# A change to a kernel

A Trainium2 kernel in raw Bass. Each change is traced through the code before it is run; then its result is given, and at the end why.

## The inputs

The reference program's inputs, by name, type and shape:

~~~text
x: float32 [3125, 128]
src: int32 [50000]
dst: int32 [50000]
edge_attr_4: float32 [50000, 4]
L0_gnn_enc_W: float32 [4, 128]
L0_gnn_enc_b: float32 [128]
L0_gnn_eW1: float32 [384, 256]
L0_gnn_eb1: float32 [256]
L0_gnn_eW2: float32 [256, 128]
L0_gnn_eb2: float32 [128]
L0_gnn_eg: float32 [128]
L0_gnn_ebeta: float32 [128]
L0_gnn_nW1: float32 [256, 256]
L0_gnn_nb1: float32 [256]
L0_gnn_nW2: float32 [256, 128]
L0_gnn_nb2: float32 [128]
L0_gnn_ng: float32 [128]
L0_gnn_nbeta: float32 [128]
~~~

## The kernel

This version passes the check below. Parts that the changes do not touch are left out, as marked.

~~~python
from contextlib import ExitStack
import concourse.bass as bass
from concourse import mybir
F32, F16, F8, I32 = mybir.dt.float32, mybir.dt.float16, mybir.dt.float8e4, mybir.dt.int32
ALU = mybir.AluOpType
ACT = mybir.ActivationFunctionType
AX = mybir.AxisListType
ds = bass.ds
P = 128
N, E = 3125, 50000
D, H, RAW, STEPS, EPS = 128, 256, 4, 4, 1e-5
TPG = 4
GE = TPG * P
G1 = -(-E // GE)
# ... lines 15 to 19 left out
CH = 5
# ... lines 21 to 23 left out
R = 4
R8 = 8
LAG = 4
# ... lines 27 to 33 left out
NEWTON = 3
NEWTON_OPS = 2 + 3 * NEWTON
def build_program(nc, x_in, src_in, dst_in, attr_in, enc_W, enc_b, eW1, eb1, eW2, eb2, eg, ebeta,
                  nW1, nb1, nW2, nb2, ng, nbeta, out):
    ctx = ExitStack()
    with ctx:
# ... lines 40 to 185 left out
        psum = ctx.enter_context(nc.psum_tensor("psum", [P, 8, 512], F32))
# ... lines 187 to 192 left out
        def nothing(*unused):
# ... lines 194 to 205 left out
        ND = Sems("node")
# ... lines 207 to 213 left out
        def newton(dve, v, y, tmp, chain, base, a=0, b=NEWTON_OPS):
# ... lines 215 to 277 left out
        def general_sp(sp):
# ... lines 279 to 289 left out
            sp.dma_start(g_all, records.rearrange("(g e) w -> g e w", e=GE)).then_inc(GS("back"), 16)
# ... lines 291 to 335 left out
        def setup_dve(dve):
# ... lines 337 to 372 left out
            done(dve.scalar_tensor_tensor(red[0:G1, 12:13], part_iota[0:G1, :], float(G1 - LAG - 4), red[0:G1, 12:13], ALU.is_ge, ALU.mult))
# ... lines 374 to 458 left out
        def general_dve(dve):
# ... lines 460 to 498 left out
            dve.wait_ge(GS("back"), 16)
# ... lines 500 to 530 left out
        class Groups:
            U = R
            def __init__(self, S, lo, hi):
                self.S, self.lo, self.hi = S, lo, hi
            def loop(self, eng, body, back, ahead):
                U = self.U
                start, end = self.lo // U, -(-(self.hi + back) // U)
                first = -(-(self.lo + back) // U)
                last = (self.hi - U - ahead) // U + 1
                if last <= first:
                    first = last = end
                for i in range(start, first):
                    body(i)
                if last > first:
                    with eng.Fori(first, last) as i:
                        body(i)
                for i in range(last, end):
                    body(i)
            def has(self, i, off):
                return not isinstance(i, int) or self.lo <= self.U * i + off < self.hi
            def runs(self, i, j):
                return not isinstance(i, int) or self.U * i + j >= self.lo
# ... lines 553 to 762 left out
        class Edge(Groups):
            U = R8
            def __init__(self, S, lo, hi, wide, per_step):
                super().__init__(S, lo, hi)
                self.wide, self.per_step = wide, per_step
            def last_step(self, s):
                return isinstance(s, int) and s == STEPS - 1
            def ring(self, s, i, off, r=R):
                return s * len(range(off % r, self.per_step, r)) + i * (self.U // r) + off // r + 1
# ... lines 772 to 776 left out
            def gathered_dyn(self, s, i, off):
                return self.rows_sem(off), self.gathered(s, off % R) + 16 * TPG * (i * (self.U // R) + off // R)
            def rows_sem(self, off):
                return self.S(f"rows{off % R}" if self.lo == 0 else f"extra_rows{off % R}")
            def newton_base(self, s, i, off):
                return (s * (self.per_step // 2) + i * (self.U // 2) + off // 2) * NEWTON_OPS
            def sp(self, sp, s):
# ... lines 784 to 814 left out
                for g in range(self.lo - 3, self.hi + LAG + 3):
                    load(g + 3)
                    load_sum(g - LAG)
                    store(g - LAG - 3)
# ... lines 819 to 822 left out
                sp.wait_ge(S("added"), c(self.hi - 1))
                fence(sp)
            def fast_sp(self, sp, s, tables_or_result):
# ... lines 826 to 862 left out
                for g in range(G1 + LAG + 6):
# ... lines 864 to 868 left out
                    if 0 <= g - LAG - 3 < G1:
                        load_sum(g - LAG - 3)
                    if 0 <= g - LAG - 6 < G1 and s < STEPS - 1:
                        store(g - LAG - 6)
# ... lines 873 to 877 left out
            def pool(self, pool, s):
                S = self.S
                if s and not self.wide:
# ... lines 881 to 893 left out
            def pe_parts(self, pe, s):
                S, U = self.S, self.U
                c = lambda i, off: s * self.per_step + U * i + off + 1
# ... lines 897 to 908 left out
                def hidden(i, off):
# ... lines 910 to 916 left out
                    if self.wide:
# ... lines 918 to 944 left out
                    if not self.has(i, off):
                        return
                    k2 = off % 2
                    if self.has(i, off - 2):
                        pe.wait_ge(S("gu"), c(i, off - 2))
                    pe.matmul(ps_v(k2), ones16[:, :], v_bias[:, :], start=True, stop=False, skip_group_check=True)
                    pe.wait_ge(S("hl"), c(i, off))
                    for t in range(TPG):
                        for half in range(2):
                            for h, w in ((hh, w2_hi), (hh, w2_lo), (hl, w2_hi)):
                                x = pe.matmul(ps_v(k2)[:, t * P:(t + 1) * P], h[k2][:, half, t * P:(t + 1) * P], w[:, half, :],
                                              start=False, stop=half == 1 and h is hl, skip_group_check=True)
                    x.then_inc(S("v"), 1)
                def node_sums(i, off):
                    if not self.has(i, off):
                        return
                    k = off % R
                    pe.wait_ge(S("el"), c(i, off))
                    if self.has(i, off - 1):
                        pe.wait_ge(S("added"), c(i, off - 1))
                    pe.wait_ge(S(f"oh{k}"), 16 * self.ring(s, i, off))
                    fence(pe)
                    for t in range(TPG):
                        for p in range(2):
                            x = pe.matmul(ps_a[:, 0:P], st_out[k][:, t, p * D:(p + 1) * D], oh[k][:, t * P:(t + 1) * P],
                                          start=t == 0 and p == 0, stop=t == TPG - 1 and p == 1, skip_group_check=True)
                    x.then_inc(S("sum"), 1)
                return turn, hidden, output, node_sums
            def pe(self, pe, s):
                turn, hidden, output, node_sums = self.pe_parts(pe, s)
                turn(0, self.lo)
                turn(0, self.lo + 1)
                def body(i):
                    for j in range(self.U):
                        hidden(i, j)
                        if self.runs(i, j):
                            turn(i, j + 2)
                        output(i, j - 1)
                        node_sums(i, j - LAG - 3)
                self.loop(pe, body, back=LAG + 3, ahead=2)
            def fast_pe(self, pe, s, node):
                turn, hidden, output, node_sums = self.pe_parts(pe, s)
                node_hidden, node_output, node_tables_of = node.pe_parts(pe, s)
                if s:
                    pe.wait_ge(ND("plo"), NT * s)
                turn(0, 0)
                turn(0, 1)
                for g in range(G1):
                    hidden(0, g)
                    turn(0, g + 2)
                    output(0, g - 1)
                    node_sums(0, g - LAG - 3)
                output(0, G1 - 1)
                node_sums(0, G1 - 7)
                node_hidden(0)
                node_sums(0, G1 - 6)
                node_hidden(1)
                node_sums(0, G1 - 5)
                pe.wait_ge(self.S("gu"), s * G1 + G1)
                node_output(0, nothing)
# ... lines 1005 to 1022 stand in the diff
                S, U = self.S, self.U
                c = lambda i, off: s * self.per_step + U * i + off + 1
                def silu(i, off):
                    if not self.has(i, off):
                        return
                    k2 = off % 2
                    act.wait_ge(S("h"), c(i, off))
                    if self.has(i, off - 2):
                        act.wait_ge(S("v"), c(i, off - 2))
                    act.activation(hh[k2], ps_h(k2), ACT.Silu).then_inc(S("hh"), 1)
                    act.activation(ps_h(k2), ps_h(k2), ACT.Silu).then_inc(S("h32"), 1)
                def squares(i, off):
                    if not self.has(i, off):
                        return
                    k2, pair = off % 2, off // 2 % 2
                    act.wait_ge(S("v"), c(i, off))
                    if self.has(i, off - 2):
                        act.wait_ge(S("sq"), c(i, off - 2))
                    if off % 2 == 0 and self.has(i, off - 4):
                        act.wait_ge(S("newton"), self.newton_base(s, i, off - 4) + NEWTON_OPS)
                    for t in range(TPG):
                        n = TPG * k2 + t
                        x = act.activation(sq[k2][:, t * P:(t + 1) * P], ps_v(k2)[:, t * P:(t + 1) * P], ACT.Square,
                                           accum_out=nv[pair][:, n:n + 1])
                    x.then_inc(S("sq"), 1)
                def turned(i, off):
                    if not self.has(i, off):
                        return
                    k2 = off % 2
                    act.wait_ge(S("transposed"), c(i, off))
                    if self.has(i, off - 2):
                        act.wait_ge(S("h"), c(i, off - 2))
                    act.copy(eT[k2].rearrange("p k e -> p (k e)"), ps_t[:, :]).then_inc(S("eT"), 1)
                def high(i, off):
                    if not self.has(i, off):
                        return
                    k = off % R
                    act.wait_ge(S("new"), c(i, off))
                    if self.has(i, off - R):
                        act.wait_ge(S("sum"), c(i, off - R))
                        if not self.last_step(s):
                            act.wait_ge(S(f"out{k}"), 16 * self.ring(s, i, off - R))
                    elif not self.wide and s:
                        act.wait_ge(S(f"out{k}"), 16 * self.ring(s - 1, 0, max(x for x in range(G1) if x % R == k)))
                    act.copy(st_out[k][:, :, 0:D], e_new[k].rearrange("p (t f) -> p t f", t=TPG)).then_inc(S("eh"), 1)
                return silu, turned, squares, high
            def act(self, act, s):
                silu, turned, squares, high = self.act_parts(act, s)
                turned(0, self.lo)
                turned(0, self.lo + 1)
                def body(i):
                    for j in range(self.U):
                        silu(i, j)
                        if self.runs(i, j):
                            turned(i, j + 2)
                        squares(i, j - 1)
                        high(i, j - LAG - 1)
                self.loop(act, body, back=LAG + 1, ahead=2)
            def fast_act(self, act, s, node):
                silu, turned, squares, high = self.act_parts(act, s)
                node_hidden, node_output, node_tables_of = node.act_parts(act, s)
                turned(0, 0)
                turned(0, 1)
                for g in range(G1):
                    silu(0, g)
                    turned(0, g + 2)
                    squares(0, g - 1)
                    high(0, g - LAG - 1)
                squares(0, G1 - 1)
                high(0, G1 - 5)
                node_hidden(0)
                high(0, G1 - 4)
                node_hidden(1)
                high(0, G1 - 3)
                node_output(0, nothing)
                high(0, G1 - 2)
# ... lines 1099 to 1115 stand in the diff
                    if not self.has(i, off):
                        return
                    k2 = off % 2
                    dve.wait_ge(S("hh"), c(i, off))
                    dve.wait_ge(S("h32"), c(i, off))
                    if self.has(i, off - 2):
                        dve.wait_ge(S("v"), c(i, off - 2))
                    dve.scalar_tensor_tensor(hl[k2], ps_h(k2), 1.0, hh[k2], ALU.mult, ALU.subtract).then_inc(S("hl"), 1)
                def gains(i, off):
                    if not self.has(i, off):
                        return
                    k, k2 = off % R, off % 2
                    dve.wait_ge(S("sq"), c(i, off))
                    if self.has(i, off - R):
                        dve.wait_ge(S("scaled"), c(i, off - R))
                    dve.tensor_tensor(gu[k].rearrange("p (t f) -> p t f", t=TPG), ps_v(k2).rearrange("p (t f) -> p t f", t=TPG),
                                      g_row[:, :].unsqueeze(1).to_broadcast([P, TPG, D]), ALU.mult).then_inc(S("gu"), 1)
                def root(i, off, a, b):
                    off = off // 2 * 2
                    if not self.has(i, off):
                        return
                    pair = off // 2 % 2
                    if a == 0:
                        dve.wait_ge(S("sq"), c(i, off + 1))
                        if self.has(i, off - 4):
                            dve.wait_ge(S("scaled"), c(i, off - 3))
                    newton(dve, nv[pair], rs[pair], nt[pair], S("newton"), self.newton_base(s, i, off), a, b)
                def scale(i, off, t):
                    if not self.has(i, off):
                        return
                    k, k8, pair, n = off % R, off % R8, off // 2 % 2, TPG * (off % 2) + t
                    if t == 0:
                        dve.wait_ge(S("newton"), self.newton_base(s, i, off) + NEWTON_OPS)
                        dve.wait_ge(S("gu"), c(i, off))
                        dve.wait_ge(S(f"st{k8}"), 16 * self.ring(s, i, off, R8))
                        if self.has(i, off - R):
                            dve.wait_ge(S("el"), c(i, off - R))
                    x = dve.scalar_tensor_tensor(e_new[k][:, t * P:(t + 1) * P], gu[k][:, t * P:(t + 1) * P],
                                                 rs[pair][:, n:n + 1], st_in[k8][:, t, D:2 * D], ALU.mult, ALU.add)
                    if t == TPG - 1:
                        x.then_inc(S("scaled"), 1)
                def add_old(i, off):
                    if not self.has(i, off):
                        return
                    k, k8 = off % R, off % R8
                    dve.wait_ge(S("scaled"), c(i, off))
                    e3 = e_new[k].rearrange("p (t f) -> p t f", t=TPG)
                    dve.scalar_tensor_tensor(e3, e3, 1.0, st_in[k8][:, :, 0:D], ALU.mult, ALU.add).then_inc(S("new"), 1)
                def low_new(i, off):
                    if not self.has(i, off):
                        return
                    k = off % R
                    dve.wait_ge(S("eh"), c(i, off))
                    dve.scalar_tensor_tensor(st_out[k][:, :, D:2 * D], e_new[k].rearrange("p (t f) -> p t f", t=TPG), 1.0,
                                             st_out[k][:, :, 0:D], ALU.mult, ALU.subtract).then_inc(S("el"), 1)
                def window(i, off):
                    if self.has(i, off):
                        return dve.value_load(win[0:1, ds(U * i + off, 1)], min_val=0, max_val=N - P)
                def add_window(i, off, w):
                    if not self.has(i, off):
                        return
                    if self.has(i, off - 1):
# ... lines 1178 to 1214 stand in the diff
        def ps_n(c, j):
            return psum[:, j % 2, 0:HALF]
        def ps_u(t):
            return psum[:, 4 + t // 4, (t % 4) * P:(t % 4) * P + P]
        def ps_p(t):
            return psum[:, (2, 6, 7)[t % 3], :]
        class Node:
            def __init__(self, S, update, tables, final):
                self.S, self.update, self.tables, self.final = S, update, tables, final
            def counts(self, s, c):
                return s * NCH + c, s * NCH + c
            def schedule(self, hidden, output, tables):
                hidden(0)
                for c in range(NCH):
                    if c + 1 < NCH:
                        hidden(c + 1)
                    output(c, lambda: tables(c - 1) if c else None)
                tables(NCH - 1)
            def pe(self, pe, s):
                self.schedule(*self.pe_parts(pe, s))
            def act(self, act, s):
                self.schedule(*self.act_parts(act, s))
            def sp(self, sp, s):
                S = self.S
                if self.tables:
                    for c in range(NCH):
                        _, b = self.counts(s, c)
                        for t in range(CH):
                            sp.wait_ge(S("plo"), CH * b + t + 1)
                            fence(sp)
                            sp.dma_start(node_tables[:, c * CW + t * P:c * CW + (t + 1) * P, :].rearrange("k n e -> n k e"),
                                         pq[t].rearrange("p k s e -> p k (s e)")).then_inc(S(f"tab{t}"), 16)
                    for t in range(CH):
                        sp.wait_ge(S(f"tab{t}"), 16 * (self.counts(s, 0)[1] + NCH))
                        fence(sp)
                if self.final:
                    for c in range(NCH):
                        sp.wait_ge(S("fin"), c + 1)
                        whole = min((c + 1) * CH, N // P) - c * CH
                        sp.dma_start(out[c * CW:c * CW + whole * P, :].rearrange("(t p) f -> p t f", p=P),
                                     xf[c % 2][:, 0:whole, :]).then_inc(S(f"xst{c % 2}"), 16)
                        if whole < CH:
                            sp.dma_start(out[N // P * P:N, :], xf[c % 2][0:N % P, whole, :]).then_inc(S("xlast"), 16)
                    sp.wait_ge(S("xst0"), 48)
                    sp.wait_ge(S("xst1"), 32)
                    sp.wait_ge(S("xlast"), 16)
            def pe_parts(self, pe, s):
                S = self.S
                def hidden(c):
                    if not self.update:
                        return
                    a, _ = self.counts(s, c)
                    for j, (half, m) in enumerate(QUARTERS):
                        if 4 * c + j >= 2:
                            pe.wait_ge(S("act1"), 4 * a + j - 1)
                        cols = slice(c * CW + half * HALF, c * CW + (half + 1) * HALF)
                        for k, rhs in enumerate((xT_all, agg)):
                            x = pe.matmul(ps_n(c, j), nw1[:, k, m * P:(m + 1) * P], rhs[:, cols], start=k == 0, stop=k == 1)
                        x.then_inc(S("hid"), 1)
                def output(c, after):
                    if not self.update:
# ... lines 1276 to 1287 left out
                def tables(c):
                    if not self.tables:
                        return
                    a, b = self.counts(s, c)
                    if self.update:
                        pe.wait_ge(S("xn"), a + 1)
                    for t in range(CH):
                        if t == CH - 1:
                            pe.wait_ge(S("xT"), 2 * b + 1)
                        elif t == 0 and c:
                            pe.wait_ge(S("xT"), 2 * b)
                        x = pe.transpose(psum[:, 3, (t % 4) * P:(t % 4 + 1) * P], x_all[:, c * CH + t, :], ident32[:, :])
                        if t >= CH - 2:
                            x.then_inc(S("xTp"), 1)
                    for t in range(CH):
                        pe.wait_ge(S("xT"), 2 * b + 1 + (t == CH - 1))
                        if t >= 3:
                            pe.wait_ge(S("plo"), CH * b + t - 2)
                        elif t < 2 and c:
                            pe.wait_ge(S("plo"), CH * b + t - 1)
                        cols = slice(c * CW + t * P, c * CW + (t + 1) * P)
                        pe.matmul(ps_p(t), xT_all[:, cols], w_pq[:, :, :].rearrange("p k h -> p (k h)"),
                                  start=True, stop=False, skip_group_check=True)
                        pe.matmul(ps_p(t)[:, 0:H], ones16[:, :], p_bias[:, :], start=False, stop=True,
                                  skip_group_check=True).then_inc(S("pq"), 1)
                return hidden, output, tables
            def act_parts(self, act, s):
                S = self.S
                def hidden(c):
                    if not self.update:
                        return
                    a, _ = self.counts(s, c)
                    if c >= 2:
                        act.wait_ge(S("u"), CH * (a - 1))
                    for j, (half, m) in enumerate(QUARTERS):
                        act.wait_ge(S("hid"), 4 * a + j + 1)
                        act.activation(hN[c % 2][:, m, half * HALF:(half + 1) * HALF], ps_n(c, j), ACT.Silu,
                                       bias=nb1_col[:, m:m + 1]).then_inc(S("act1"), 1)
                def output(c, after):
                    if not self.update:
                        return after()
                    a, _ = self.counts(s, c)
                    if c >= 2:
                        act.wait_ge(S("usq"), a - 1)
                        act.wait_ge(S("scaled"), a - 1)
                    for t in range(CH):
                        act.wait_ge(S("u"), CH * a + max(t + 1, 4))
                        x = act.activation(sqn[c % 2][:, t * D:(t + 1) * D], ps_u(t), ACT.Square,
                                           accum_out=stn[c % 2][:, t:t + 1])
                    x.then_inc(S("usq"), 1)
                    after()
                def tables(c):
                    if not self.tables:
                        return
                    _, b = self.counts(s, c)
                    for part, tiles in enumerate((CH - 1, 1)):
                        act.wait_ge(S("xTp"), 2 * b + part + 1)
                        first = c * CW + part * (CH - 1) * P
                        act.copy(xT_all[:, first:first + tiles * P], psum[:, 3, 0:tiles * P]).then_inc(S("xT"), 1)
                    for t in range(CH):
                        act.wait_ge(S("pq"), CH * b + t + 1)
                        if c:
# ... lines 1350 to 1356 stand in the diff
                    dve.wait_ge(S("usq"), a + 1)
                    y, k = nvn[:, 0:CH], c % 2
                    for t in range(CH):
                        newton(dve, stn[k][:, 0:CH], y, ntn[:, 0:CH], S("newton"), NEWTON_OPS * a, 2 * t, 2 * t + 2)
                        low(t)
                    newton(dve, stn[k][:, 0:CH], y, ntn[:, 0:CH], S("newton"), NEWTON_OPS * a, 2 * CH, NEWTON_OPS)
                    dve.wait_ge(S("newton"), NEWTON_OPS * a + NEWTON_OPS)
                    for t in range(CH):
                        x = dve.scalar_tensor_tensor(un[:, t, :], ps_u(t), nvn[:, t:t + 1], ng_row[:, :], ALU.mult, ALU.mult)
                    x.then_inc(S("scaled"), 1)
                    xc = x_all[:, c * CH:(c + 1) * CH, :]
                    dve.wait_ge(S("scaled"), a + 1)
                    dve.tensor_tensor(un, un, nbeta_row[:, :].unsqueeze(1).to_broadcast([P, CH, D]), ALU.add).then_inc(S("shifted"), 1)
                    dve.wait_ge(S("shifted"), a + 1)
                    dve.tensor_tensor(xc, xc, un, ALU.add).then_inc(S("xn"), 1)
                def last_norm(c):
                    a, _ = self.counts(s, c)
                    xk = xf[c % 2]
                    steps = 4 * c
                    def done(n, x):
                        x.then_inc(S("final"), 1)
                        dve.wait_ge(S("final"), steps + n)
                    dve.wait_ge(S("xn"), a + 1)
                    if c >= 2:
                        dve.wait_ge(S(f"xst{c % 2}"), 16 * (c // 2))
                    done(1, dve.tensor_tensor(xk, x_all[:, c * CH:(c + 1) * CH, :], x0_all[:, c * CH:(c + 1) * CH, :], ALU.add))
                    for t in range(CH):
                        x = dve.bn_stats(bst[:, t, :], xk[:, t, :])
                    done(2, x)
                    for t in range(CH):
                        x = dve.bn_aggr(bag[:, t, :], bst[:, t, :])
                    done(3, x)
                    done(4, dve.tensor_scalar(vf, bag[:, :, 1:2].rearrange("p t s -> p (t s)"), float(D), None, ALU.mult))
                    newton(dve, vf, nvf, ntf, S("newton2"), NEWTON_OPS * c)
                    dve.wait_ge(S("newton2"), NEWTON_OPS * c + NEWTON_OPS)
                    for t in range(CH):
                        x = dve.tensor_scalar(xk[:, t, :], xk[:, t, :], bag[:, t, 0:1], nvf[:, t:t + 1], ALU.subtract, ALU.mult)
                    x.then_inc(S("fin"), 1)
                def low(c, t):
                    if not self.tables or c < 0:
                        return
                    _, b = self.counts(s, c)
# ... lines 1399 to 1410 stand in the diff
                    low(NCH - 1, t)
        node_mid = Node(ND, True, True, False)
        node_end = Node(ND, True, False, True)
        def general_or_not(eng, then, otherwise=lambda: None):
            with eng.If(eng.value_load(flag[0:1, 0:1], min_val=0, max_val=1) > 0):
                then()
            with eng.Else():
                eng.nop()
                otherwise()
        def step_bias(dve, s):
            k = SU("bias")
            dve.tensor_tensor(beta_sum[:, :], beta_sum[:, :], beta_col[:, :], ALU.add).then_inc(k, 1)
            dve.tensor_tensor(p_bias32[:, :], p_bias32[:, :], beta_w1[:, :], ALU.add).then_inc(k, 1)
            dve.wait_ge(k, s * 5 + 2)
            n = [s * 5 + 2]
            def done(i):
                i.then_inc(k, 1)
                n[0] = n[0] + 1
                dve.wait_ge(k, n[0])
            pair_p_bias(done, dve)
            dve.tensor_scalar(agg[:, :], degree[:, :], beta_sum[:, :], None, ALU.mult).then_inc(SU("seeded"), 1)
            dve.wait_ge(SU("seeded"), s + 1)
        def general_steps(eng, init_extra, begin, edges, edges_extra, node, last_node, end_phase, looped):
            def step(s, node):
                eng.wait_ge(phase, 3 + 3 * s)
                fence(eng)
                begin(eng, s)
                edges(eng, s)
                end_phase()
                eng.wait_ge(phase, 3 + 3 * s + 1)
                fence(eng)
                edges_extra(eng, s)
                end_phase()
                eng.wait_ge(phase, 3 + 3 * s + 2)
                fence(eng)
                node(eng, s)
                end_phase()
            eng.wait_ge(phase, 2)
            init_extra(eng)
            end_phase()
            if looped:
                with eng.Fori(0, STEPS - 1) as s:
                    step(s, node)
            else:
                for s in range(STEPS - 1):
                    step(s, node)
            step(STEPS - 1, last_node)
        def node_of(s):
            return node_end if s == STEPS - 1 else node_mid
        @block.sync
        def _(sp):
            def end_phase():
                sp.sem_inc(phase, 1)
            def fast():
                for s in range(STEPS):
                    F1.fast_sp(sp, s, node_of(s).sp)
            setup_sp(sp)
            sp.wait_ge(phase, 1)
            I1.sp(sp)
            sp.sem_inc(phase, 1)
            general_or_not(sp, lambda: general_steps(sp, I2.sp, nothing, S1.sp, S2.sp, node_mid.sp, node_end.sp, end_phase, False), fast)
        @block.gpsimd
        def _(pool):
            def fast():
                pool.wait_ge(phase, 2)
                for s in range(STEPS):
                    F1.pool(pool, s)
            setup_pool(pool)
            pool.wait_ge(phase, 1)
            I1.pool(pool)
            general_or_not(pool, lambda: general_steps(pool, I2.pool, nothing, S1.pool, S2.pool, nothing, nothing, nothing, False), fast)
        @block.vector
        def _(dve):
            def fast():
# ... lines 1485 to 1492 stand in the diff
            general_or_not(dve, lambda: general_steps(dve, I2.dve, step_bias, S1.dve, S2.dve, node_mid.dve, node_end.dve, nothing, True), fast)
        @block.scalar
        def _(act):
            def fast():
                act.wait_ge(phase, 2)
                for s in range(STEPS):
                    F1.fast_act(act, s, node_of(s))
            setup_act(act)
            act.wait_ge(phase, 1)
            I1.act(act)
            general_or_not(act, lambda: general_steps(act, I2.act, nothing, S1.act, S2.act, node_mid.act, node_end.act, nothing, True), fast)
        @block.tensor
        def _(pe):
            def fast():
                pe.wait_ge(phase, 2)
                for s in range(STEPS):
                    F1.fast_pe(pe, s, node_of(s))
            setup_pe(pe)
            pe.wait_ge(phase, 1)
            I1.pe(pe)
            general_or_not(pe, lambda: general_steps(pe, I2.pe, nothing, S1.pe, S2.pe, node_mid.pe, node_end.pe, nothing, True), fast)
_INS = ['x', 'src', 'dst', 'edge_attr_4', 'L0_gnn_enc_W', 'L0_gnn_enc_b', 'L0_gnn_eW1', 'L0_gnn_eb1',
        'L0_gnn_eW2', 'L0_gnn_eb2', 'L0_gnn_eg', 'L0_gnn_ebeta', 'L0_gnn_nW1', 'L0_gnn_nb1', 'L0_gnn_nW2',
        'L0_gnn_nb2', 'L0_gnn_ng', 'L0_gnn_nbeta']
def kernel(**inputs):
    import numpy as _np
    import concourse.bacc as _bacc
    from concourse import mybir as _mybir
    from concourse.bass_utils import run_bass_kernel_spmd as _run
    nc = _bacc.Bacc("TRN2", target_bir_lowering=False, num_devices=1)
    arrays, args = {}, []
    for name in _INS:
        a = _np.ascontiguousarray(inputs[name])
        arrays[f"in_{name}"] = a
        args.append(nc.dram_tensor(f"in_{name}", a.shape, _mybir.dt.from_np(a.dtype), kind="ExternalInput").ap())
    args.append(nc.dram_tensor("out_0", (N, D), _mybir.dt.float32, kind="ExternalOutput").ap())
    build_program(nc, *args)
    r = _run(nc, [arrays], core_ids=[0])
    return r.results[0]["out_0"]
~~~

## The check

Each version is built for the chip and then run in the instruction-level simulator with its race detector on. The run must end, and the outputs must be finite and agree with the reference within bounds. A version can fail by a data race, a semaphore race, a deadlock, NaN or inf, wrong values, a read of memory that it has not written, or a refusal by the build. The simulator fills memory that was never written with NaN and refuses most reads of bytes that still belong to an earlier tile.

## Change 1, to the kernel above

~~~diff
--- before.py
+++ after.py
@@ -1005,18 +1005,18 @@
                 node_sums(0, G1 - 4)
                 node_hidden(2)
                 node_sums(0, G1 - 3)
+                node_output(1, nothing)
                 node_sums(0, G1 - 2)
+                node_hidden(3)
                 node_sums(0, G1 - 1)
-                node_output(1, nothing)
+                node_output(2, nothing)
                 node_tables_of(0)
-                node_hidden(3)
-                node_output(2, nothing)
+                node_output(3, nothing)
                 node_tables_of(1)
                 pe.wait_ge(self.S("added"), s * G1 + G1)
                 node_hidden(4)
-                node_output(3, nothing)
+                node_output(4, nothing)
                 node_tables_of(2)
-                node_output(4, nothing)
                 node_tables_of(3)
                 node_tables_of(4)
             def act_parts(self, act, s):
@@ -1099,17 +1099,17 @@
                 node_hidden(2)
                 high(0, G1 - 1)
                 node_output(1, nothing)
-                node_tables_of(0)
                 node_hidden(3)
                 node_output(2, nothing)
+                node_tables_of(0)
+                node_output(3, nothing)
                 node_tables_of(1)
                 node_hidden(4)
-                node_output(3, nothing)
+                node_output(4, nothing)
                 node_tables_of(2)
-                node_output(4, nothing)
                 node_tables_of(3)
                 node_tables_of(4)
-            def dve(self, dve, s):
+            def dve_slots(self, dve, s):
                 S, U = self.S, self.U
                 c = lambda i, off: s * self.per_step + U * i + off + 1
                 def low(i, off):
@@ -1178,37 +1178,68 @@
                         dve.wait_ge(S("added"), c(i, off - 1))
                     dve.wait_ge(S("sum"), c(i, off))
                     dve.tensor_tensor(agg[:, ds(w, P)], agg[:, ds(w, P)], ps_a[:, 0:P], ALU.add).then_inc(S("added"), 1)
+                def slot(i, j):
+                    w = window(i, j - LAG - 3)
+                    low(i, j)
+                    if j % 2:
+                        root(i, j - 3, 0, 1)
+                        add_window(i, j - LAG - 3, w)
+                        root(i, j - 3, 1, 2)
+                        for t in range(TPG):
+                            root(i, j - 3, t + 2, t + 3)
+                            scale(i, j - LAG, t)
+                        root(i, j - 3, 6, 7)
+                        low_new(i, j - LAG - 2)
+                        root(i, j - 3, 7, 8)
+                        add_old(i, j - LAG)
+                        root(i, j - 3, 8, 9)
+                        gains(i, j - 1)
+                    else:
+                        root(i, j - 4, 9, 10)
+                        add_window(i, j - LAG - 3, w)
+                        root(i, j - 4, 10, NEWTON_OPS)
+                        low_new(i, j - LAG - 2)
+                        for t in range(TPG):
+                            scale(i, j - LAG, t)
+                        add_old(i, j - LAG)
+                        gains(i, j - 1)
+                return slot
+            def dve(self, dve, s):
+                slot = self.dve_slots(dve, s)
                 def body(i):
-                    for j in range(U):
-                        w = window(i, j - LAG - 3)
-                        low(i, j)
-                        if j % 2:
-                            root(i, j - 3, 0, 1)
-                            add_window(i, j - LAG - 3, w)
-                            root(i, j - 3, 1, 2)
-                            for t in range(TPG):
-                                root(i, j - 3, t + 2, t + 3)
-                                scale(i, j - LAG, t)
-                            root(i, j - 3, 6, 7)
-                            low_new(i, j - LAG - 2)
-                            root(i, j - 3, 7, 8)
-                            add_old(i, j - LAG)
-                            root(i, j - 3, 8, 9)
-                            gains(i, j - 1)
-                        else:
-                            root(i, j - 4, 9, 10)
-                            add_window(i, j - LAG - 3, w)
-                            root(i, j - 4, 10, NEWTON_OPS)
-                            low_new(i, j - LAG - 2)
-                            for t in range(TPG):
-                                scale(i, j - LAG, t)
-                            add_old(i, j - LAG)
-                            gains(i, j - 1)
-                if self.wide:
-                    self.loop(dve, body, back=LAG + 3, ahead=0)
-                else:
-                    for i in range(-(-(G1 + LAG + 3) // U)):
-                        body(i)
+                    for j in range(self.U):
+                        slot(i, j)
+                self.loop(dve, body, back=LAG + 3, ahead=0)
+            def fast_dve(self, dve, s, node):
+                slot = self.dve_slots(dve, s)
+                update, low, last_norm = node.dve_parts(dve, s)
+                for g in range(G1 + 4):
+                    slot(0, g)
+                update(0, nothing)
+                slot(0, G1 + 4)
+                update(1, nothing)
+                slot(0, G1 + 5)
+                slot(0, G1 + 6)
+                if node.final:
+                    last_norm(0)
+                    update(2, nothing)
+                    last_norm(1)
+                    update(3, nothing)
+                    last_norm(2)
+                    update(4, nothing)
+                    last_norm(3)
+                    last_norm(4)
+                    return
+                update(2, nothing)
+                for t in range(CH):
+                    low(0, t)
+                update(3, nothing)
+                for t in range(CH):
+                    low(1, t)
+                update(4, lambda t: low(2, t))
+                for c in (3, 4):
+                    for t in range(CH):
+                        low(c, t)
         F1, S1, S2 = Edge(ES, 0, G1, False, G1), Edge(ES, 0, G1, True, G2), Edge(ES, G1, G2, True, G2)
         HALF = CW // 2
         QUARTERS = [(half, m) for half in range(2) for m in range(2)]
@@ -1350,7 +1381,7 @@
                             act.wait_ge(S(f"tab{t}"), 16 * b)
                         act.copy(pq[t][:, :, 0, :], ps_p(t).rearrange("p (k h) -> p k h", k=2)).then_inc(S("phi"), 1)
                 return hidden, output, tables
-            def dve(self, dve, s):
+            def dve_parts(self, dve, s):
                 S = self.S
                 def update(c, low):
                     a, _ = self.counts(s, c)
@@ -1399,12 +1430,11 @@
                     dve.wait_ge(S("phi"), CH * b + t + 1)
                     dve.tensor_tensor(pq[t][:, :, 1, :], ps_p(t).rearrange("p (k h) -> p k h", k=2),
                                       pq[t][:, :, 0, :], ALU.subtract).then_inc(S("plo"), 1)
+                return update, low, last_norm
+            def dve(self, dve, s):
+                update, low, last_norm = self.dve_parts(dve, s)
                 for c in range(NCH):
-                    if self.update:
-                        update(c, lambda t: low(c - 1, t))
-                    else:
-                        for t in range(CH):
-                            low(c - 1, t)
+                    update(c, lambda t: low(c - 1, t))
                     if self.final:
                         last_norm(c)
                 for t in range(CH):
@@ -1485,8 +1515,7 @@
                 dve.wait_ge(phase, 2)
                 for s in range(STEPS):
                     step_bias(dve, s)
-                    F1.dve(dve, s)
-                    node_of(s).dve(dve, s)
+                    F1.fast_dve(dve, s, node_of(s))
             setup_dve(dve)
             dve.wait_ge(phase, 1)
             I1.dve(dve)
~~~

### Trace

1. The diff, in order.
 - `fast_pe`: node outputs and tables move. The new tail is output(1) after sums(G1-3), sums(G1-2), hidden(3), sums(G1-1), output(2), tables(0), output(3), tables(1), the wait on `added`, hidden(4), output(4), tables(2..4).
 - `fast_act`: the same reordering of hidden(3), output(2..4) and tables.
 - `Edge.dve` becomes `dve_slots`, `dve` and `fast_dve`. Node updates go between slots G1+3, G1+4 and G1+5. This touches `ps_a`, `agg`, `ps_u`, and semaphores `added`, `xn`, `scaled`.
 - `Node.dve` is split into `dve_parts` and `dve`, and its `update` false branch goes.
 - The vector block calls `F1.fast_dve`.

2. Sizes: GE = 512, so G1 = 98, U = 8 and LAG = 4. The old DVE loop made ceil(105/8) = 14 trips, or 112 slots. The new one runs g = 0..101, then 102, 103, 104. Is any piece of work lost? The latest piece is `add_window(j - 7)`, whose last group 97 falls in slot 104. The last root pair, 96/97, starts at j-3 = 96 (slot 99) and ends at j-4 = 96 (slot 100). `gains(97)` is in slot 98. Nothing is lost. Index parity matches too, because U is even and `slot(0, g)` gives `off` = g directly.

3. General path: `dve` now always uses `self.loop(..., back=LAG + 3, ahead=0)`, which S1 and S2 used already as wide instances. F1 is the only instance printed as not wide, and it moves to `fast_dve`. `node_mid` and `node_end` both have `update` True, so the removed branch serves neither.

4. Can the interleaving deadlock before update(0)? Slots 0..101 cover add_window(94), which needs sum(94). PE reaches sums(94) after node_output(0), whose printed wait `gu` = 98 is met in slot 98. It then waits on `el`(94) from slot 100 and `added`(93) from slot 100. Update(0) waits `usq` 1. Act gives that in output(0) after high(95), which needs `new`(95) (slot 99) and sum(91). That is satisfiable.

5. Slot 102 needs sum(95): PE passes hidden(2), whose `act1` comes from Act hidden(2). That follows Act high(96), which needs `new`(96) and sum(92). Update(1) needs `usq` 2, thus PE output(1), which precedes sums(96) in the new order. Slot 103 needs sum(96), after `el`(96) and `added`(95) from slot 102. Slot 104 needs sum(97), after hidden(3) and `el`(97) from slot 103. Act hidden(3) comes after output(1). No cycle shows.

6. Later in a middle step: update(2) needs Act output(2), before tables(0) on both engines. PE tables(0) at t = 3 wants `plo` = 1, which `low(0, 0)` gives after update(2). Update(3) follows `low(0, *)`, and PE/Act output(3) follows tables(0). `low(1, *)` matches tables(1) before hidden(4). Update(4) waits `usq` 5 before `low(2, t)`, while output(4) precedes tables(2) on PE and Act. In the last step the tables are empty and updates 0..4 run in order. There is no deadlock in the printed waits.

7. PSUM against edge work. hidden(0) uses banks 0 and 1 after output(97) waited for `hl`, so the reads of `ps_h` are over. Node output uses banks 4 and 5 after `gu` = 98. Both orders remain.

8. Which bank holds `ps_a`? Its definition is left out. PE writes banks 0 and 1 in hidden(0) directly after node_sums(91), while add_window(91) may still be reading `ps_a`. PE writes banks 4 and 5 in output(0) directly after node_sums(93), with only the `gu` wait printed, and `gu` = 98 comes in slot 98 while add_window(93) is in slot 100. The passing code therefore leaves `ps_a` in bank 2, 3, 6 or 7. Tables uses precisely those: transposes in `psum[:, 3, ...]`, and `ps_p(t)` in `(2, 6, 7)[t % 3]`.

9. Does anything order add_window(97)'s read of `ps_a` before tables(0)'s writes? Last trip, s = 0: PE issues node_sums(97), which waits `added` for group 96 only, then output(2), then tables(0). Tables(0) waits `xn` ≥ 1. DVE gives that in update(0), before slots 102, 103 and 104. The transposes of tiles 0..3 into bank 3 need no further wait. Matmuls for t = 0, 1, 2 into banks 2, 6, 7 wait only on `xT`. With c = 0 the `t < 2 and c` wait does not apply, and the `plo` wait starts at t = 3.

10. Could Act carry the missing order? `xT` comes from Act tables(0), after Act output(2), which waits `scaled` ≥ a-1 = 1 and `usq` 1. That is again update(0). Act's last edge wait on DVE is `new`(97), slot 101. Could PE output(2) carry it? Lines 1276-1287 are left out. Reuse of banks 4 and 5 calls for chunk 1's `scaled`, from update(1), issued before slot 103. Even that value says nothing of slot 104. The printed `pe.wait_ge(self.S("added"), s * G1 + G1)` stands after tables(1), too late.

11. Was that gap closed before the diff? Yes: `F1.dve` ran whole before `node_of(s).dve`, so `xn` ≥ 1 implied `added` = 98. Moving update(0) ahead of slots 102..104 removes that implied order. The DVE read of `ps_a` and the PE write to the same bank and quadrants are now unordered. The Trainium skill's PSUM page says a TensorE write against a VectorE read in one bank × quadrant raises a collision error, and that the hardware neither arbitrates nor stalls.

12. `agg`: hidden(3) reads columns 1920..2559 while adds 96 and 97 may be pending. The flag in `setup_dve` tests windows of groups from G1-8 = 90 upward, with the threshold left out. hidden(4) alone has the `added` wait. This stays open but is likely excluded by the flag. `agg` is not needed for the finding.

13. Weighing: deadlock is not indicated, and no slot work is lost. The strongest fault is the unordered pair add_window(97) and tables(0) in every step with tables. In time, output(2)'s matmuls may separate them, so values would probably stay right, but no semaphore orders them. The forecast is a data race of the PSUM kind, with the unseen output waits as the main doubt.

Verdict before the run: it fails with a data race (chance of passing: 27 in 100).

### Result

The version failed with a data race.

~~~text
PsumBankConflict: PSUM bank conflict (core 0): PE WRITE(psum) and the earlier DVE READ(psum) both use PSUM bank 7, partitions 0-31, and nothing orders them: the earlier instruction is DVE instruction #1977 and engine PE is only synchronized with DVE instructions through #1976.
Prior Instruction I-58162 : DVE TensorTensor out=[dt.float32@agg_set:R[DVE_tmp_58165][[3200, 128], [1, 128]]] in=[dt.float32@agg_set:R[DVE_tmp_58165][[3200, 128], [1, 128]], dt.float32@psum_set+3584:[[4096, 128], [1, 128]]] op=AluOpType.add  update:S[edge_added]++1
Current Instruction I-101041 :  PE Matmult wait:S[node_xT]>=1 out=[dt.float32@psum_set+3584:[[4096, 128], [1, 512]]] in=[dt.float32@w_pq_set:[[512, 128], [1, 512]], dt.float32@xT_all_set+256:[[3200, 128], [1, 128]]] start_tensor_calc=True stop_tensor_calc=False tile_size=(128, 128) tile_position=(0, 0) 
~~~

## Trying a fix

Step 9 found it. Offset 3584 is 7 × 512, so `ps_a` is bank 7; the DVE read updating `edge_added`, likely #1977, is add_window(97). PE's matmul waiting `node_xT` ≥ 1 with input offset 256 is tile 2 of tables(0). `added` ≥ 98 must precede tables(0).

~~~diff
--- before.py
+++ after.py
@@ -1011,8 +1011,8 @@
                 node_sums(0, G1 - 1)
                 node_output(2, nothing)
+                pe.wait_ge(self.S("added"), s * G1 + G1)
                 node_tables_of(0)
                 node_output(3, nothing)
                 node_tables_of(1)
-                pe.wait_ge(self.S("added"), s * G1 + G1)
                 node_hidden(4)
                 node_output(4, nothing)
~~~

The moved wait orders the last `ps_a` read before any table write and still precedes hidden(4). It should not deadlock: slot 104 needs only sum(97), issued earlier by PE, and update(2) comes after it. The remaining risk is hidden(3), which reads `agg` before adds 96 and 97 are known complete; the flag and the late windows likely keep those columns apart. Left-out output waits are a smaller doubt, so a pass is likely. Chance of passing: 84 in 100.

The patched version passed the check.

The patched version passed, which confirms the order and that slot 104 can still finish before tables(0); it was not run on a chip. The moved wait cures the fault and adds no wait. The order is needed only before tile 2's matmul, the first write of tables(0) to bank 7; placed before tables(0), the wait also holds back the transposes and the matmuls of tiles 0 and 1, which write other banks. In a step with tables, output(3) and tables(1) on PE could not overlap the last add before the patch either: the matmul of tile 3 in tables(0) waits for `plo`, which `low(0, 0)` gives after slot 104. That the flag and the late windows keep `node_hidden(3)`'s columns apart from adds 96 and 97 remains a guess at left-out lines.

## Why change 1 failed

The deciding rule comes from the message and from the Trainium skill's PSUM page: two engines on one bank and quadrant need an order. In the original kernel `F1.dve` finished before the node updates, so `xn` ≥ 1 gave PE that order. The page says the chip does not arbitrate and a reader can get wrong data, so an overlap on a chip could spoil the last add into `agg` (not run).

The trace in hindsight. The forecast was right. Steps 9 and 11 decided it, and they hold. The result settles the bank that step 8 could only narrow down: `ps_a` uses bank 7. It also settles step 10, which rested on left-out lines 1276-1287: no wait there reaches the read. Step 12's "likely excluded by the flag" is a guess about left-out lines, and the patched version has the same placement of `node_hidden(3)`, before the moved wait. Step 13's "values would probably stay right" is not settled by any run. The deadlock walk in steps 4 to 6 agrees with the patched version, which keeps the same DVE interleaving and ran to its end.

To carry over. When node work is interleaved into the last slots of edge work, list each wait that used to imply the whole edge phase was finished, and check that the last access of each shared PSUM bank is still ordered before the next access by another engine to the same bank and quadrants.
